# Patch pooling, scan-based token mixer and routed mixture-of-experts feed-forward block

A Trainium2 kernel in raw Bass, and a series of changes to it. Each change is traced through the code, then its result is given.

The kernel handles 64 images in pairs, with a loop iteration of 36 slots in which the feed-forward stage of one pair overlaps the mixer and patch pooling of later pairs. The sync engine loads image chunks into a ring of seven, stores results, and spreads each image's gates through `routed_gates_dram` into `gate_bc` and `alpha_bc`, which are broadcast over 128 partitions. Each image has 18 hidden tiles: ScalarE applies the Silu, GpSimd multiplies 12 tiles by `gate_bc` and 6 by `alpha_bc`, and VectorE forms the product and its low part. VectorE also runs the pooling sums and most of the statistics, scan arithmetic and routing, with TensorE multiplying into PSUM. In the main loop the order between engines, and much of it within one engine, is made by explicit semaphore counts, most of them derived from the image, pair or slot index.

## The inputs

The reference program's inputs, by name, type and shape:

~~~text
x: float32 [64, 12, 224, 224]
txt: float32 [64, 128, 192]
L0_tok_channel_weights: float32 [12, 192]
L0_attn_ln_g: float32 [192]
L0_attn_ln_b: float32 [192]
L0_attn_W_in: float32 [192, 384]
L0_attn_b_in: float32 [384]
L0_attn_W_conv: float32 [384, 1, 4]
L0_attn_b_conv: float32 [384]
L0_attn_W_xp: float32 [384, 208]
L0_attn_b_xp: float32 [208]
L0_attn_W_dt: float32 [384, 16]
L0_attn_b_dt: float32 [16]
L0_attn_W_us: float32 [16, 192]
L0_attn_b_us: float32 [192]
L0_attn_W_out: float32 [384, 192]
L0_attn_b_out: float32 [192]
L0_ffn_router_w: float32 [192, 8]
L0_ffn_w_gate: float32 [8, 192, 192]
L0_ffn_w_up: float32 [8, 192, 192]
L0_ffn_w_down: float32 [8, 192, 192]
L0_ffn_ws_gate: float32 [192, 768]
L0_ffn_ws_up: float32 [192, 768]
L0_ffn_ws_down: float32 [768, 192]
L0_ffn_sg_w: float32 [192, 1]
L0_ffn_sg_b: float32 [1]
~~~

## The kernel

This version passes the check below. Parts that the changes do not touch are left out, as marked.

~~~python
from contextlib import ExitStack
import concourse.bass as bass
from concourse import mybir
F32 = mybir.dt.float32
F32R = mybir.dt.float32r
U32 = mybir.dt.uint32
ALU = mybir.AluOpType
ACT = mybir.ActivationFunctionType
AX_X = mybir.AxisListType.X
P = 128
SLOTS = 36
RING = 7
CHUNKS = 21
FIRST_POOL = 13
PE_JOBS = {
    (0, 0): ("pool", 0), (2, 0): ("us01", 1), (2, 1): ("us2", 1), (3, 0): ("mixA", 0), (3, 1): ("mixC", 0),
    (4, 0): ("pool", 1), (4, 1): ("in0", 0), (5, 0): ("in1", 0), (5, 1): ("in2", 0),
    (6, 0): ("mlpA", 1), (6, 1): ("mlpC", 1), (7, 0): ("mixA", 1), (7, 1): ("mixC", 1),
    (8, 0): ("in0", 1), (8, 1): ("route", 1), (9, 0): ("act01", 0), (9, 1): ("act2", 0),
    (10, 0): ("in1", 1), (10, 1): ("in2", 1), (11, 1): ("gates", 1), (14, 1): ("act01", 1), (15, 0): ("act2", 1),
    (16, 1): ("dt", 0), (17, 0): ("ds", 0),
    (24, 0): ("us01", 0), (24, 1): ("us2", 0), (27, 0): ("mlpA", 0), (27, 1): ("mlpC", 0),
    (28, 1): ("route", 0), (31, 0): ("gates", 0),
}
TAIL = ("us01", "us2", "mlpA", "mlpC", "route", "gates")
def build(nc, x, txt, cw, ln_g, ln_b, W_in, b_in, W_conv, b_conv, W_xp, b_xp, W_dt, b_dt, W_us, b_us,
          W_out, b_out, router_w, w_gate, w_up, w_down, ws_gate, ws_up, ws_down, sg_w, sg_b, out):
    B, C, HW, _ = x.shape
    D = cw.shape[1]
    PATCH = 16
    G = HW // PATCH
    IMG = G * G
    L = out.shape[1]
    TM = L // 3
    E1 = W_in.shape[1]
    KE = E1 // P
    NST = W_dt.shape[1]
    NX = D + 2 * NST
    R = D - P
    NE = router_w.shape[1]
    RT = NE * w_gate.shape[2] // P
    ST = ws_gate.shape[1] // P
    T = RT + ST
    NP = B // 2
    CH = 2 * G * PATCH
    EPS = 1e-5
    assert 3 * TM == L and L - IMG == txt.shape[1] and 2 * T == SLOTS and NP >= 5 and C == 12
    x_rows = x.rearrange("b c h w -> (b c) h w")
    routed_gates_dram = nc.dram_tensor("routed_gates", [16, L], F32).ap()
    ctx = ExitStack()
    with ctx:
        def sb(name, shape, dt=F32):
            return ctx.enter_context(nc.sbuf_tensor(name, shape, dt))
        def sem(name):
            return ctx.enter_context(nc.semaphore(name))
# ... lines 56 to 73 left out
        lnb = sb("lnb", [P, 4])
        biota = sb("biota", [P, NE])
        khalf = sb("khalf", [32, L])
        power = sb("power", [P, 3])
# ... lines 78 to 111 left out
        gs = sb("gs", [9, L])
        gate_bc = sb("gate_bc", [P, NE, L])
        alpha_bc = sb("alpha_bc", [P, 2, L])
        hid = sb("hid", [P, 3, L])
        hid_hi = sb("hid_hi", [P, 3, L], F32R)
        hid_lo = sb("hid_lo", [P, 3, L], F32R)
        gb_flat = gate_bc[:, :, :].rearrange("p e l -> p (e l)")
        STG = 4 * D
# ... lines 120 to 129 left out
        wxpT = [xnf_flat[:, 0:E1], xnf_flat[0:R, E1:2 * E1]]
        al_flat = alpha_bc[:, :, :].rearrange("p b l -> p (b l)")
        uslT = [al_flat[:, 0:2 * P].rearrange("p (b c) -> p b c", b=2),
                al_flat[0:R, 2 * P:4 * P].rearrange("p (b c) -> p b c", b=2)]
# ... lines 134 to 143 left out
        GA, GC, BIN, BCV, BDT, BDS, SGB, MHI, MLO = 0, 1, 4, 7, 13, 14, 15, 16, 17
        USC, XPC = 18, 20
        gu = ctx.enter_context(nc.psum_tensor("gu", [P, 4, 512], F32))
        acc = ctx.enter_context(nc.psum_tensor("acc", [P, 3, 512], F32))
        misc = ctx.enter_context(nc.psum_tensor("misc", [P, 512], F32))
# ... lines 149 to 171 left out
        s_dup = sem("normalised_tail_doubled")
        s_mixhi, s_mixlo, s_mixc0, s_mixc = sem("mixA_hi_ready"), sem("mixA_lo_ready"), sem("mixC_hi_ready"), sem("mixC_ready")
        s_xin = sem("conv_input_ready")
        s_tap = sem("conv_taps")
        s_silu1 = sem("mixer_silu")
        s_acthi = sem("act_hi_ready")
        s_actlo = sem("act_lo_ready")
        s_yz = sem("yz_evacuated")
        s_hy = sem("h_plus_y")
        s_zs = sem("zs_ready")
        s_dtev = sem("dt_evacuated")
        s_dsev = sem("ds_evacuated")
        s_exp1, s_ln, s_exp2, s_tanh1, s_tanhk = (sem(n) for n in ("exp_az", "ln_w", "exp_half_dt", "tanh_half_dt", "tanh_half_kdt"))
        s_scan = sem("scan_chain")
        s_scan_w = sem("scan_w")
        s_dtdone = sem("dt_ready")
        s_kd = sem("kdt_ready")
        s_ab = sem("scan_inputs")
        s_usf = sem("us_float")
        s_ushi = sem("us_hi")
        s_uslo = sem("us_lo")
        s_hf = sem("hf_ready")
        s_statf = sem("mlp_stats_chain")
        s_mvf, s_rstdf_a, s_rstdf, s_normf, s_dupf = (sem(n) for n in ("mlp_mean_var", "mlp_variance_scaled", "mlp_rstd", "mlp_normalised",
                                                                  "mlp_normalised_doubled"))
        s_mlphi, s_mlplo, s_mlpc0, s_mlpc = sem("mlpA_hi_ready"), sem("mlpA_lo_ready"), sem("mlpC_hi_ready"), sem("mlpC_ready")
        s_lg = sem("logits_evacuated")
        s_gate = sem("gates_chain")
        s_diff = sem("logit_difference")
        s_gtanh = sem("gate_tanh")
        s_gt = sem("gates_token_major")
        s_gs = sem("gates_feature_major")
        s_gdram = sem("gates_in_dram")
        s_gbc = sem("routed_gates_loaded")
        s_abc = [sem(f"alpha_loaded{b}") for b in range(2)]
        s_g, s_u, s_sil, s_gated, s_hid, s_hi, s_lo, s_down = (sem(n) for n in (
            "gate_projected", "up_projected", "silu_done", "gated", "hidden_ready", "hidden_hi", "hidden_lo", "down_projected"))
        s_res1 = sem("result_half")
        s_res = sem("result_ready")
        s_out = sem("result_stored")
        SMALL_COUNT = 59
        block = ctx.enter_context(nc.Block())
        def wait(eng, s, value):
            if isinstance(value, int) and value <= 0:
                return
            eng.wait_ge(s, value)
        def parts(i):
            return dict(mlp=i >= 0, carry=i >= 1, mix=-1 <= i <= NP - 2, pool=i <= NP - 3)
        def iterations(eng, body, loop_to):
            for i in (-2, -1, 0):
                body(i, **parts(i))
            with eng.Fori(1, loop_to + 1) as i:
                body(i, **parts(1))
            for i in range(loop_to + 1, NP):
                body(i, **parts(i))
        FULL = NP - 3
        def job_at(slot, place, mlp, mix):
            job = PE_JOBS.get((slot, place))
            if job is None:
                return None
            name, b = job
            ahead = 0 if (name in TAIL and b == 1) else 1
            return (name, b, ahead) if (mlp if ahead == 0 else mix) else None
        def evacuated(name, beta, q):
            return {
                "pool": (s_tokens, beta + 1), "mixA": (s_mixlo, beta + 1), "mixC": (s_mixc, beta + 1),
                "in0": (s_xin, 3 * beta + 1), "in1": (s_xin, 3 * beta + 2), "in2": (s_xin, 3 * beta + 3),
                "act01": (s_yz, 2 * beta + 1), "act2": (s_yz, 2 * beta + 2), "dt": (s_dtev, q + 1), "ds": (s_dsev, q + 1),
                "us01": (s_hf, 2 * beta + 1), "us2": (s_hf, 2 * beta + 2), "mlpA": (s_mlplo, beta + 1),
                "mlpC": (s_mlpc, beta + 1), "route": (s_lg, beta + 1), "gates": (s_gs, beta + 1),
            }[name]
        ORDER = [(k, PE_JOBS[k]) for k in sorted(PE_JOBS)]
        PIECES = 17
        PIECE_LOADS = [16] * 6 + [32] * 6 + [16] * 5
        def piece_loaded(n):
            return sum(PIECE_LOADS[m] for m in range(n % 3, n + 1, 3))
        def piece_at(n):
            if n < 12:
                hi, lo = ((upA_hi, upA_lo), (upC_hi, upC_lo))[n // 6]
                k = n % 6
                at = {0: 0, 1: STG, 2: 4 * STG, 3: 2 * STG, 4: 3 * STG, 5: 5 * STG}[k]
                return hi[:, at:at + STG], lo[:, at:at + STG], STG
            tiles = 4 if n < 16 else 2
            t = 4 * (n - 12)
            return down[:, t:t + tiles, 0:D], down[:, t:t + tiles, D:2 * D], tiles * D
        def gate_col(t):
            return P * t if t < RT else 4 * STG + P * (t - RT)
        def up_col(t):
            return 2 * STG + P * t if t < RT else 5 * STG + P * (t - RT)
        @block.sync
        def _(sp):
            def load_chunk(q, c):
                tile, j = divmod(c, G // 2)
                for k in range(2):
                    row = PATCH * (2 * j + k)
                    sp.dma_start(ring[:, c % RING, HW * k:HW * (k + 1)],
                                 x_rows[bass.ds(2 * C * q + 8 * tile, 8), row:row + PATCH, :]).then_inc(s_chunk[c % RING], 16)
            def load_text(q, b):
                src = txt[bass.ds(2 * q + b, 1), :, :].rearrange("b t d -> (b t) d")
                cut = 2 * TM - IMG
                sp.dma_start(h[IMG - TM:TM, b, 1, :], src[0:cut, :]).then_inc(s_txt[b], 16)
                sp.dma_start(h[0:TM, b, 2, :], src[cut:cut + TM, :]).then_inc(s_txt[b], 16)
            def store(beta):
                wait(sp, s_res, beta + 1)
                dst = out[bass.ds(beta, 1), :, :].rearrange("b (m p) d -> p (b m) d", p=TM)
                sp.dma_start(dst, res[0:TM, :, :]).then_inc(s_out, 16)
            def spread_gates(beta, b, q):
                wait(sp, s_gs, beta + 1)
                if isinstance(beta, int) and beta == 0:
                    sp.wait_ge(s_stage_lo, PIECES)
                    sp.wait_ge(s_prep_w, 1)
                sp.dma_start(routed_gates_dram[0:NE + 1, :], gs[:, :]).then_inc(s_gdram, 16)
                wait(sp, s_gdram, 16 * (beta + 1))
                wait(sp, s_gated, T * (beta - 1))
                sp.dma_start(alpha_bc[:, b, :], routed_gates_dram[NE:NE + 1, :].broadcast_to([P, L])).then_inc(s_abc[b], 16)
                wait(sp, s_gated, T * (beta - 1) + RT)
                sp.dma_start(gate_bc[:, :, :].rearrange("p e l -> p (e l)"),
                             routed_gates_dram[0:NE, :].rearrange("(o e) l -> o (e l)", o=1).broadcast_to([P, NE * L])
                             ).then_inc(s_gbc, 16)
                wait(sp, s_gbc, 16 * (beta + 1))
                wait(sp, s_abc[b], 16 * (q + 1))
            def iteration(i, mlp, carry, mix, pool):
                more = pool and (not isinstance(i, int) or i <= NP - 4)
                if carry:
                    store(2 * i - 1)
                if mix:
                    wait(sp, s_hf, 2 * (2 * i + 1) + 2 if mlp else 0)
                    load_text(i + 1, 1)
                if mlp:
                    spread_gates(2 * i + 1, 1, i)
                for c in range(CHUNKS):
                    slot = FIRST_POOL + c
                    if mlp and slot == 21:
                        store(2 * i)
                    if mix and slot == 31:
                        spread_gates(2 * i + 2, 0, i + 1)
                    if pool and slot == 27:
                        if mix:
                            wait(sp, s_hf, 2 * (2 * i + 2) + 2)
                        load_text(i + 2, 0)
                    if pool and c + RING < CHUNKS:
                        wait(sp, s_pooled, CHUNKS * (i + 2) + c + 1)
                        load_chunk(i + 2, c + RING)
                    elif more and c + RING >= CHUNKS:
                        wait(sp, s_pooled, CHUNKS * (i + 2) + c + 1)
                        load_chunk(i + 3, c + RING - CHUNKS)
            for c in range(RING):
                load_chunk(0, c)
            pieces = []
            for part in range(2):
                for w, ws in ((w_gate, ws_gate), (w_up, ws_up)):
                    rows = slice(0, P) if part == 0 else slice(P, D)
                    pieces += [(part, w[0:4, rows, :].rearrange("e d n -> d e n")), (part, w[4:8, rows, :].rearrange("e d n -> d e n")),
                               (part, ws[rows, :])]
            wd = w_down.rearrange("e n d -> (e n) d")
            pieces += [(2, wd[4 * P * k:4 * P * (k + 1), :].rearrange("(t p) d -> p t d", p=P)) for k in range(3)]
            pieces += [(2, ws_down[0:4 * P, :].rearrange("(t p) d -> p t d", p=P)),
                       (2, ws_down[4 * P:6 * P, :].rearrange("(t p) d -> p t d", p=P))]
            for n, (part, src) in enumerate(pieces):
                wait(sp, s_stage_lo, n - 2)
                dst = stage[n % 3]
                if len(src.shape) == 3:
                    dst = dst[:, 0:src.shape[1] * D].rearrange("p (e n) -> p e n", n=D)
                if part == 1:
                    sp.dma_start(dst[0:R], src).then_inc(s_stage[n % 3], 16)
                    sp.dma_start(dst[R:P], src).then_inc(s_stage[n % 3], 16)
                else:
                    sp.dma_start(dst, src).then_inc(s_stage[n % 3], 16)
            iterations(sp, iteration, NP - 4)
            store(2 * NP - 1)
            wait(sp, s_out, 16 * 2 * NP)
        @block.gpsimd
        def _(pool):
            pool.memset(chan[:, :, :], 0.0).then_inc(s_zeroed, 1)
            pool.memset(woutf_st[:, :, :], 0.0).then_inc(s_zeroed, 1)
            pool.memset(bout_st, 0.0).then_inc(s_zeroed, 1)
            pool.memset(rt_st[:, :, :], 0.0).then_inc(s_zeroed, 1)
            pool.memset(ident[:, :], 0.0).then_inc(s_const_chain, 1)
            pool.wait_ge(s_const_chain, 1)
            pool.affine_select(out=ident[:, :], in_=ident[:, :], compare_op=ALU.not_equal, fill=1.0, base=0,
                               pattern=[[-1, P]], channel_multiplier=1).then_inc(s_const, 1)
            pool.memset(col[:, MHI:MHI + 1], 1.0).then_inc(s_const_chain, 1)
            pool.memset(col[:, MLO:MLO + 1], 1.0).then_inc(s_const_chain, 1)
            pool.wait_ge(s_const_chain, 3)
            pool.affine_select(out=col[:, MHI:MHI + 1], in_=col[:, MHI:MHI + 1], compare_op=ALU.is_ge, fill=0.0,
                               base=63, pattern=[[0, 1]], channel_multiplier=-1).then_inc(s_const_chain, 1)
            pool.affine_select(out=col[:, MLO:MLO + 1], in_=col[:, MLO:MLO + 1], compare_op=ALU.is_ge, fill=0.0,
                               base=-64, pattern=[[0, 1]], channel_multiplier=1).then_inc(s_const_chain, 1)
            pool.wait_ge(s_const_chain, 5)
            pool.affine_select(out=col[:, MHI:MHI + 1], in_=col[:, MHI:MHI + 1], compare_op=ALU.not_equal, fill=1.0,
                               base=-96, pattern=[[0, 1]], channel_multiplier=1).then_inc(s_const, 1)
            pool.affine_select(out=col[:, MLO:MLO + 1], in_=col[:, MLO:MLO + 1], compare_op=ALU.not_equal, fill=0.0,
                               base=-96, pattern=[[0, 1]], channel_multiplier=1).then_inc(s_const, 1)
            pool.iota(iota_i[:, :], pattern=[[-1, L]], base=L - 1, channel_multiplier=0).then_inc(s_const_chain, 1)
            pool.wait_ge(s_const_chain, 6)
            pool.tensor_copy(khalf[:, :], iota_i[0:32, :]).then_inc(s_const_chain, 1)
            pool.tensor_copy(biota[:, :], iota_i[:, L - NE:L]).then_inc(s_const_chain, 1)
            pool.wait_ge(s_const_chain, 8)
            pool.tensor_scalar(khalf[:, :], khalf[:, :], 0.5, None, ALU.mult).then_inc(s_const, 1)
            pool.tensor_scalar(biota[:, :], biota[:, :], -1.0, float(NE - 1), ALU.mult, ALU.add).then_inc(s_const, 1)
            pool.memset(power[:, :], -0.5).then_inc(s_const, 1)
            pool.memset(xin[:, :, 0:3], 0.0).then_inc(s_const, 1)
            def gate_step(i, s):
                n, b, t = SLOTS * i + s, s // T, s % T
                wait(pool, s_sil, n + 1)
                buf = hid[:, s % 3, :]
                if t == 0:
                    wait(pool, s_gbc, 16 * (2 * i + b + 1))
                if t < RT:
                    lo_e, hi_e = (P * t) // D, (P * t + P - 1) // D
                    if lo_e == hi_e:
                        pool.tensor_tensor(buf, buf, gate_bc[:, lo_e, :], ALU.mult).then_inc(s_gated, 1)
                    else:
                        pool.tensor_tensor(hid[0:64, s % 3, :], hid[0:64, s % 3, :], gate_bc[0:64, lo_e, :], ALU.mult)
                        wait(pool, s_gated, n)
                        pool.tensor_tensor(hid[64:P, s % 3, :], hid[64:P, s % 3, :], gate_bc[64:P, hi_e, :],
                                           ALU.mult).then_inc(s_gated, 1)
                        wait(pool, s_gated, n + 1)
                else:
                    if t == RT:
                        wait(pool, s_abc[b], 16 * (i + 1))
                    pool.tensor_tensor(buf, buf, alpha_bc[:, b, :], ALU.mult).then_inc(s_gated, 1)
            def rstd_of(beta, k, ready, done):
                wait(pool, ready, beta + 1)
                pool.tensor_tensor(rstd[0:TM, k, :], rstd[0:TM, k, :], power[0:TM, :], ALU.pow).then_inc(done, 1)
            def add_y(beta, b, k):
                wait(pool, s_yz, 2 * beta + k + 1)
                m = slice(0, 2) if k == 0 else slice(2, 3)
                pool.tensor_tensor(h[0:TM, b, m, :], h[0:TM, b, m, :], yz[0:TM, m, 0:D], ALU.add).then_inc(s_hy, 1)
                pool.tensor_copy(
                    zs[0:TM, m, :].rearrange("p m (k b n) -> p m k b n", k=2, b=2)[:, :, :, b, :],
                    yz[0:TM, m, D:NX].rearrange("p m (k n) -> p m k n", k=2)).then_inc(s_zs, 1)
            def iteration(i, mlp, carry, mix, pool_):
                for s in range(SLOTS):
                    if mlp:
                        gate_step(i, s)
                    if mix and s in (1, 5):
                        rstd_of(2 * i + 2 + (s == 5), int(s == 5), s_rstd_a, s_rstd)
                    if mlp and s == 4:
                        rstd_of(2 * i + 1, 3, s_rstdf_a, s_rstdf)
                    if mix and s == 25:
                        rstd_of(2 * i + 2, 2, s_rstdf_a, s_rstdf)
                    if mix and s in (10, 11):
                        add_y(2 * i + 2, 0, s - 10)
                    if mix and s in (15, 16):
                        add_y(2 * i + 3, 1, s - 15)
                    if mix and s == 19:
                        wait(pool, s_exp2, i + 2)
                        pool.tensor_tensor(sc[5], sc[0], sc[0], ALU.mult).then_inc(s_ab, 1)
                        wait(pool, s_dsev, i + 2)
                        pool.tensor_tensor(sc[2], sc[2], sc[0], ALU.mult).then_inc(s_ab, 1)
            iterations(pool, lambda i, mlp, carry, mix, pool: iteration(i, mlp, carry, mix, pool), FULL)
        @block.scalar
        def _(act):
            loads = []
            def load(dst, src):
                act.dma_start(dst, src, allow_slow_non_contiguous=True).then_inc(s_small, 16)
                loads.append(1)
            def column(ap):
                return ap.rearrange("(p o) -> p o", o=1)
# ... lines 432 to 438 left out
            for b in range(2):
                load(col[NST * b:NST * (b + 1), BDT:BDT + 1], column(b_dt))
                load(col[NST * b:NST * (b + 1), BDS:BDS + 1], column(b_xp[D:D + NST]))
            load(col[:, SGB:SGB + 1], sg_b.rearrange("(p o) -> p o", o=1).broadcast_to([P, 1]))
            load(col[:, USC:USC + 1], column(b_us[0:P]))
            load(col[0:R, USC + 1:USC + 2], column(b_us[P:D]))
# ... lines 445 to 459 left out
            load(bout_st[97:98, :], b_out.rearrange("(o d) -> o d", o=1))
            load(rt_st[:, 0, 0:NE], router_w[0:P, :])
            load(rt_st[:, 0, NE:NE + 1], sg_w[0:P, :])
            for half in range(2):
                load(rt_st[R * half:R * (half + 1), 1, 0:NE], router_w[P:D, :])
                load(rt_st[R * half:R * (half + 1), 1, NE:NE + 1], sg_w[P:D, :])
            for k, (first, rows) in enumerate(((0, range(8)), (8, range(4)), (0, range(4, 8)), (4, range(8)))):
                for n, r in enumerate(rows):
                    load(chan[PATCH * r:PATCH * (r + 1), k, :], cw[first + n:first + n + 1, :].broadcast_to([PATCH, D]))
            assert len(loads) == SMALL_COUNT, len(loads)
            for f in range(KE):
# ... lines 471 to 483 left out
            def evac_pool(beta, b):
                wait(act, s_job["pool"], beta + 1)
                wait(act, s_hf, 2 * beta - 2)
                act.activation(h[0:TM, b, 0, :], misc[0:TM, 0:D], ACT.Copy)
                act.activation(h[0:IMG - TM, b, 1, :], misc[0:IMG - TM, D:2 * D], ACT.Copy).then_inc(s_tokens, 1)
            def double_tail(beta, norm, done, dst):
                wait(act, norm, beta + 1)
                act.activation(dst[0:TM, :, D:2 * P], dst[0:TM, :, P:D], ACT.Copy).then_inc(done, 1)
            def evac_hi(beta, job, dst, done):
                wait(act, job, beta + 1)
                act.activation(dst, misc[:, 0:L], ACT.Copy).then_inc(done, 1)
            def evac_in(beta, e):
                k = 3 * beta + e
                wait(act, s_job["in"], k + 1)
                wait(act, s_actlo, k - 2)
                act.activation(xin[:, e, 3:3 + L], misc[:, 0:L], ACT.Identity,
                               bias=binf[:, e:e + 1])
                act.activation(conv[:, e, :], misc[:, 0:L], ACT.Identity, bias=bconv[:, e:e + 1],
                               scale=taps[:, e, 3:4]).then_inc(s_xin, 1)
            def silu_mix(beta, e):
                k = 3 * beta + e
                wait(act, s_tap, 3 * (k + 1))
                act.activation(xin[:, e, 3:3 + L], conv[:, e, :], ACT.Silu).then_inc(s_silu1, 1)
                if e == 0:
                    wait(act, s_job["act"], 2 * beta)
                act.activation(act_hi[:, e, :], conv[:, e, :], ACT.Silu).then_inc(s_acthi, 1)
            def evac_act(beta, k):
                wait(act, s_job["act"], 2 * beta + k + 1)
                if k == 0:
                    wait(act, s_zs, 2 * beta)
                    act.activation(yz[0:TM, 0:2, :], misc[0:TM, 0:2 * NX].rearrange("p (m n) -> p m n", m=2),
                                   ACT.Copy).then_inc(s_yz, 1)
                else:
                    act.activation(yz[0:TM, 2, :], misc[0:TM, 0:NX], ACT.Copy).then_inc(s_yz, 1)
            def scan_dt(q):
                wait(act, s_job["dt"], q + 1)
                act.activation(sc[0], misc[0:32, 0:L], ACT.Abs, bias=col[0:32, BDT:BDT + 1]).then_inc(s_exp1, 1)
                act.activation(sc[1], misc[0:32, 0:L], ACT.Relu, bias=col[0:32, BDT:BDT + 1]).then_inc(s_dtev, 1)
            def scan_ds(q):
                wait(act, s_job["ds"], q + 1)
                act.activation(sc[2], misc[0:32, 0:L], ACT.Identity, bias=col[0:32, BDS:BDS + 1]).then_inc(s_dsev, 1)
            def scan_exp(q):
                act.preload_act_table_set("natural_log_exp_and_others")
                wait(act, s_exp1, 2 * q + 1)
                act.activation(sc[0], sc[0], ACT.Exp, scale=-1.0).then_inc(s_exp1, 1)
                wait(act, s_scan_w, q + 1)
                act.activation(sc[4], sc[3], ACT.Ln).then_inc(s_ln, 1)
                wait(act, s_dtdone, q + 1)
                act.activation(sc[0], sc[4], ACT.Exp, scale=-0.5).then_inc(s_exp2, 1)
            def scan_tanh(q):
                wait(act, s_dtdone, q + 1)
                act.activation(sc[1], sc[4], ACT.Tanh, scale=0.5).then_inc(s_tanh1, 1)
                wait(act, s_kd, q + 1)
                act.activation(sc[3], sc[3], ACT.Tanh).then_inc(s_tanhk, 1)
            def us_hi(q):
                wait(act, s_usf, q + 1)
                act.activation(us[0:32, :], sc[1], ACT.Copy).then_inc(s_ushi, 1)
                act.activation(us[64:96, :], sc[1], ACT.Copy).then_inc(s_ushi, 1)
            def gate_tanh(beta):
                wait(act, s_diff, beta + 1)
                act.activation(gsc[0:TM, 1, :], gsc[0:TM, 0, :], ACT.Tanh, scale=-0.5)
                act.activation(gsc[0:TM, 2, :], logit[0:TM, :, NE], ACT.Tanh, scale=0.5,
                               bias=sgbh[0:TM, :]).then_inc(s_gtanh, 1)
            def evac_gates(beta):
                wait(act, s_job["gates"], beta + 1)
                wait(act, s_gdram, 16 * beta)
                act.activation(gs[:, :], misc[0:NE + 1, 0:L], ACT.Copy).then_inc(s_gs, 1)
            def hidden_hi(i, s):
                n = SLOTS * i + s
                wait(act, s_hid, n + 1)
                wait(act, s_down, n - 2)
                act.activation(hid_hi[:, s % 3, :], hid[:, s % 3, :], ACT.Copy).then_inc(s_hi, 1)
            def silu_step(i, s):
                n = SLOTS * i + s
                wait(act, s_g, n + 1)
                wait(act, s_lo, n - 2)
                act.activation(hid[:, s % 3, :], gu[:, 2 * (s % 2), 0:L], ACT.Silu).then_inc(s_sil, 1)
# ... lines 561 to 587 left out
            def iteration(i, mlp, carry, mix, pool):
                for s in range(SLOTS):
                    if mlp and (s > 0 or carry):
                        if s == 0:
                            hidden_hi(i - 1, SLOTS - 1)
                        else:
                            hidden_hi(i, s - 1)
                    if mlp:
                        silu_step(i, s)
                    if mix and s in (2, 6):
                        double_tail(2 * i + 2 + (s == 6), s_norm, s_dup, xn)
                    if mlp and s == 5:
                        double_tail(2 * i + 1, s_normf, s_dupf, xnf)
                    if mix and s == 26:
                        double_tail(2 * i + 2, s_normf, s_dupf, xnf)
                    if mix and s in (6, 7, 8):
                        silu_mix(2 * i + 2, s - 6)
                    if mix and s in (10, 12, 13):
                        silu_mix(2 * i + 3, (10, 12, 13).index(s))
                    evac(i, job_at(s, 0, mlp, mix))
                    if mix and s == 18:
                        scan_exp(i + 1)
                    if mix and s == 19:
                        scan_tanh(i + 1)
                    if mix and s == 23:
                        us_hi(i + 1)
                    if mlp and s == 10:
                        gate_tanh(2 * i + 1)
                    if mix and s == 30:
                        gate_tanh(2 * i + 2)
                    evac(i, job_at(s, 1, mlp, mix))
# ... lines 619 to 621 left out
        def _(dve):
            steps = [0]
            def chain(ins):
                steps[0] += 1
                ins.then_inc(s_prep_dve, 1)
                dve.wait_ge(s_prep_dve, steps[0])
# ... lines 628 to 677 left out
            def pool_chunk(q, c):
# ... lines 679 to 682 left out
                dve.tensor_reduce(pooled[:, tile, 2 * G * j:2 * G * (j + 1)],
                                  ring[:, c % RING, :].rearrange("p (t k) -> p t k", k=PATCH), AX_X,
                                  ALU.add).then_inc(s_pooled, 1)
            def settle(s, value):
                wait(dve, s, value)
                dve.memset(settled[:, :], 0.0)
            def stats_of(beta, b, k, src, chain_sem, aggregated, done, slope, offset):
                for m in range(3):
                    ins = dve.bn_stats(stats[0:TM, k, m, :], src[0:TM, b, m, :])
                ins.then_inc(chain_sem, 1)
                settle(chain_sem, beta + 1)
                for m in range(3):
                    ins = dve.bn_aggr(mv[0:TM, k, m, :], stats[0:TM, k, m, :])
# ... lines 696 to 698 left out
            def normalise(beta, b, k, src, dst, ready, done, own):
                wait(dve, ready, beta + 1)
                wait(dve, own, beta + 1)
                for m in range(3):
                    ins = dve.tensor_scalar(dst[0:TM, m, 0:D], src[0:TM, b, m, :], mv[0:TM, k, m, 0:1],
                                            rstd[0:TM, k, m:m + 1], ALU.subtract, ALU.mult)
                ins.then_inc(done, 1)
            def split_A(beta, hi_ready, hi, lo, done):
                wait(dve, hi_ready, beta + 1)
                dve.tensor_tensor(lo, misc[:, 0:L], hi.bitcast(F32), ALU.subtract).then_inc(done, 1)
            def split_C(beta, hi_ready, both, done):
                wait(dve, hi_ready, beta + 1)
                dve.tensor_tensor(both[64:P], misc[64:P, 0:L], both[64:P].bitcast(F32), ALU.subtract).then_inc(done, 1)
            def conv_taps(beta, e):
                k = 3 * beta + e
                wait(dve, s_xin, k + 1)
                for j in range(3):
                    if j:
                        wait(dve, s_tap, 3 * k + j)
                    dve.scalar_tensor_tensor(conv[:, e, :], xin[:, e, 2 - j:2 - j + L], taps[:, e, 2 - j:3 - j],
                                             conv[:, e, :], ALU.mult, ALU.add).then_inc(s_tap, 1)
            def act_lo_of(beta, e):
                wait(dve, s_acthi, 3 * beta + e + 1)
                dve.tensor_tensor(act_lo[:, e, :], xin[:, e, 3:3 + L], act_hi[:, e, :].bitcast(F32),
                                  ALU.subtract).then_inc(s_actlo, 1)
            def scan_1(q):
                wait(dve, s_exp1, 2 * q + 2)
                dve.tensor_scalar(sc[3], sc[0], 1.0, None, ALU.add).then_inc(s_scan_w, 1)
                wait(dve, s_ln, q + 1)
                base = 13 * q
                wait(dve, s_scan_w, q + 1)
                dve.scalar_tensor_tensor(sc[3], sc[3], -1.0, sc[0], ALU.add, ALU.subtract).then_inc(s_scan, 1)
                wait(dve, s_scan, base + 1)
                dve.tensor_tensor(sc[4], sc[4], sc[3], ALU.subtract).then_inc(s_scan, 1)
                wait(dve, s_scan, base + 2)
                dve.scalar_tensor_tensor(sc[4], sc[0], 0.69, sc[4], ALU.mult, ALU.max).then_inc(s_scan, 1)
                wait(dve, s_scan, base + 3)
                wait(dve, s_dtev, q + 1)
                dve.tensor_tensor(sc[4], sc[4], sc[1], ALU.add).then_inc(s_dtdone, 1)
                wait(dve, s_dtdone, q + 1)
                dve.tensor_tensor(sc[3], sc[4], khalf[:, :], ALU.mult).then_inc(s_kd, 1)
            def scan_2(q, part):
                base = 13 * q + 3
                if part == 0:
                    wait(dve, s_ab, 2 * q + 2)
                    dve.tensor_tensor_scan(sc[6], sc[5], sc[2], 0.0, ALU.mult, ALU.add).then_inc(s_scan, 1)
                    wait(dve, s_tanh1, q + 1)
                    wait(dve, s_tanhk, q + 1)
                    dve.tensor_scalar(sc[4], sc[1], 2.0, 1e-30, ALU.mult, ALU.max).then_inc(s_scan, 1)
                    wait(dve, s_scan, base + 2)
                    dve.scalar_tensor_tensor(sc[0], sc[3], 1.0, sc[4], ALU.add, ALU.mult).then_inc(s_scan, 1)
                    dve.scalar_tensor_tensor(sc[1], sc[1], 1.0, sc[2], ALU.add, ALU.mult).then_inc(s_scan, 1)
                elif part == 1:
                    wait(dve, s_scan, base + 3)
                    dve.reciprocal(sc[0], sc[0]).then_inc(s_scan, 1)
                elif part == 2:
                    wait(dve, s_scan, base + 4)
                    dve.scalar_tensor_tensor(sc[1], sc[3], 2.0, sc[1], ALU.mult, ALU.mult).then_inc(s_scan, 1)
                    wait(dve, s_scan, base + 5)
                    dve.tensor_tensor(sc[4], sc[4], sc[0], ALU.mult).then_inc(s_scan, 1)
                    wait(dve, s_scan, base + 6)
                    dve.tensor_tensor(sc[1], sc[1], sc[0], ALU.mult).then_inc(s_scan, 1)
                    wait(dve, s_scan, base + 7)
                    dve.scalar_tensor_tensor(sc[3], sc[3], -1.0, sc[4], ALU.add, ALU.mult).then_inc(s_scan, 1)
                else:
                    wait(dve, s_scan, base + 9)
                    dve.tensor_tensor(sc[3], sc[3], sc[6], ALU.mult).then_inc(s_scan, 1)
                    wait(dve, s_scan, base + 10)
                    dve.tensor_tensor(sc[1], sc[1], sc[3], ALU.subtract).then_inc(s_usf, 1)
            def us_lo(q):
                wait(dve, s_ushi, 2 * q + 1)
                dve.tensor_tensor(us[32:64, :], sc[1], us[0:32, :].bitcast(F32), ALU.subtract).then_inc(s_uslo, 1)
            def evac_us(beta, b, k):
                wait(dve, s_job["us"], 2 * beta + k + 1)
                wait(dve, s_hy, 2 * beta + k + 1)
                m = slice(0, 2) if k == 0 else slice(2, 3)
                n = 2 if k == 0 else 1
                dve.tensor_tensor(hf[0:TM, b, m, :], misc[0:TM, 0:n * D].rearrange("p (m d) -> p m d", m=n),
                                  h[0:TM, b, m, :], ALU.add).then_inc(s_hf, 1)
            def evac_route(beta):
                wait(dve, s_job["route"], beta + 1)
                dve.tensor_copy(lg[0:TM, :, :], misc[0:TM, 0:96].rearrange("p (m n) -> p m n", m=3)).then_inc(s_lg, 1)
            GCH = 8
            def gates_1(beta):
                base = GCH * beta
                wait(dve, s_lg, beta + 1)
                dve.tensor_tensor(logit[0:TM, :, :], lg[0:TM, :, 0:16], lg[0:TM, :, 16:32], ALU.add).then_inc(s_gate, 1)
                settle(s_gate, base + 1)
                for m in range(3):
                    ins = dve.max(top[0:TM, m, :], logit[0:TM, m, 0:NE])
                ins.then_inc(s_gate, 1)
                wait(dve, s_gate, base + 2)
                dve.tensor_tensor(gsc[0:TM, 0, :], top[0:TM, :, 1], top[0:TM, :, 0], ALU.subtract).then_inc(s_diff, 1)
                for m in range(3):
                    ins = dve.max_index(topi[0:TM, m, :], top[0:TM, m, :], logit[0:TM, m, 0:NE])
                ins.then_inc(s_gate, 1)
                wait(dve, s_gate, base + 3)
                dve.tensor_copy(topf[0:TM, :, :], topi[0:TM, :, :]).then_inc(s_gate, 1)
                wait(dve, s_gate, base + 4)
                for r in range(2):
                    ins = dve.tensor_tensor(pick[0:TM, r, :, :],
                                            biota[0:TM, :].unsqueeze(1).broadcast_to([TM, 3, NE]),
                                            topf[0:TM, :, r:r + 1].broadcast_to([TM, 3, NE]), ALU.is_equal)
                ins.then_inc(s_gate, 1)
            def gates_2(beta):
                base = GCH * beta + 5
                wait(dve, s_gtanh, beta + 1)
                g = gsc[0:TM, :, :]
                dve.tensor_scalar(g[:, 3, :], g[:, 1, :], 0.5, 0.5, ALU.mult, ALU.add)
                dve.tensor_scalar(g[:, 4, :], g[:, 1, :], -0.5, 0.5, ALU.mult, ALU.add)
                dve.tensor_scalar(g[:, 5, :], g[:, 2, :], -0.5, 0.5, ALU.mult, ALU.add)
                dve.tensor_scalar(gt[0:TM, :, NE], g[:, 2, :], 0.5, 0.5, ALU.mult, ALU.add).then_inc(s_gate, 1)
                wait(dve, s_gate, base + 1)
                dve.tensor_tensor(g[:, 6, :], g[:, 3, :], g[:, 5, :], ALU.mult)
                dve.tensor_tensor(g[:, 7, :], g[:, 4, :], g[:, 5, :], ALU.mult).then_inc(s_gate, 1)
                wait(dve, s_gate, base + 2)
                for r in range(2):
                    ins = dve.tensor_tensor(pick[0:TM, r, :, :], pick[0:TM, r, :, :],
                                            g[:, 6 + r, :].unsqueeze(2).broadcast_to([TM, 3, NE]), ALU.mult)
                ins.then_inc(s_gate, 1)
                wait(dve, s_gate, base + 3)
                dve.tensor_tensor(gt[0:TM, :, 0:NE], pick[0:TM, 0, :, :], pick[0:TM, 1, :, :], ALU.add).then_inc(s_gt, 1)
            def hidden(i, s):
                n = SLOTS * i + s
                wait(dve, s_u, n + 1)
                wait(dve, s_gated, n + 1)
                dve.tensor_tensor(hid[:, s % 3, :], gu[:, 2 * (s % 2) + 1, 0:L], hid[:, s % 3, :], ALU.mult).then_inc(s_hid, 1)
            def hidden_lo(i, s):
                n = SLOTS * i + s
                wait(dve, s_hi, n + 1)
                wait(dve, s_down, n - 2)
                dve.tensor_tensor(hid_lo[:, s % 3, :], hid[:, s % 3, :], hid_hi[:, s % 3, :].bitcast(F32),
                                  ALU.subtract).then_inc(s_lo, 1)
            def result(beta, b):
                wait(dve, s_down, T * (beta + 1))
                wait(dve, s_out, 16 * beta)
                dve.tensor_tensor(res[0:TM, :, :], acc[0:TM, :, 0:D], hf[0:TM, b, :, :], ALU.add).then_inc(s_res1, 1)
                wait(dve, s_res1, beta + 1)
                dve.tensor_tensor(res[0:TM, :, :], acc[0:TM, :, D:2 * D], res[0:TM, :, :], ALU.add).then_inc(s_res, 1)
# ... lines 838 to 927 left out
        def _(pe):
            def mm(dst, w, m, start, stop):
                return nc.tensor.matmul(dst, w, m, start=start, stop=stop)
# ... lines 931 to 981 left out
            def transposes(src, at):
                for m in range(3):
                    last = nc.tensor.transpose(misc[:, TM * m:TM * (m + 1)], src[0:TM, m, at:at + P], ident[0:TM, 0:TM])
                return last
            def job(i, name, b, ahead):
# ... lines 987 to 1045 left out
                elif name == "gates":
                    wait(pe, s_gt, beta + 1)
                    for m in range(3):
                        last = nc.tensor.transpose(misc[0:NE + 1, TM * m:TM * (m + 1)], gt[0:TM, m, :], ident[0:TM, 0:TM])
                    last.then_inc(s_job["gates"], 1)
            def place(i, s, k, mlp, mix):
# ... lines 1052 to 1066 left out
            def iteration(i, mlp, carry, mix, pool):
                for s in range(SLOTS):
                    if mlp:
                        up_step(i, s)
                    place(i, s, 0, mlp, mix)
                    if mlp and s >= 2:
                        down_step(i, s - 2)
                    if carry and s < 2:
                        down_step(i - 1, SLOTS - 2 + s)
                    place(i, s, 1, mlp, mix)
                if isinstance(i, int) and i == -1:
                    pe.wait_ge(s_stage_lo, PIECES)
# ... lines 1079 to 1081 left out
_OUT = ((64, 324, 192), "float32")
_INS = ["x", "txt", "L0_tok_channel_weights"] + ["L0_attn_" + n for n in (
    "ln_g", "ln_b", "W_in", "b_in", "W_conv", "b_conv", "W_xp", "b_xp", "W_dt", "b_dt", "W_us", "b_us", "W_out", "b_out")] + [
    "L0_ffn_" + n for n in ("router_w", "w_gate", "w_up", "w_down", "ws_gate", "ws_up", "ws_down", "sg_w", "sg_b")]
def kernel(**inputs):
# ... lines 1087 to 1092 left out
    for name in _INS:
        a = _np.ascontiguousarray(inputs[name])
        arrays[f"in_{name}_dram"] = a
        args.append(nc.dram_tensor(f"in_{name}_dram", a.shape, _mybir.dt.from_np(a.dtype), kind="ExternalInput").ap())
    shape = (inputs["x"].shape[0],) + _OUT[0][1:]
    result = nc.dram_tensor("out_0_dram", shape, _mybir.dt.from_np(_np.dtype(_OUT[1])), kind="ExternalOutput").ap()
# ... lines 1099 to 1102 left out
~~~

## The check

Each version is built for the chip and then run in the instruction-level simulator with its race detector on. The run must end, and the outputs must be finite and agree with the reference within bounds. A version can fail by a data race (a PSUM bank conflict among them), a semaphore race, a deadlock, NaN or inf, wrong values, a read of memory that it has not written, or a refusal by the build. The simulator fills memory that was never written with NaN and refuses most reads of bytes that still belong to an earlier tile.

## Change 1, to the kernel above

This one passes the check and is taken as given; a later change starts from it.

~~~diff
--- before.py
+++ after.py
@@ -275,21 +275,18 @@
                 wait(sp, s_res, beta + 1)
                 dst = out[bass.ds(beta, 1), :, :].rearrange("b (m p) d -> p (b m) d", p=TM)
                 sp.dma_start(dst, res[0:TM, :, :]).then_inc(s_out, 16)
-            def spread_gates(beta, b, q):
-                wait(sp, s_gs, beta + 1)
+            def spread_gates(beta, b):
                 if isinstance(beta, int) and beta == 0:
                     sp.wait_ge(s_stage_lo, PIECES)
                     sp.wait_ge(s_prep_w, 1)
+                wait(sp, s_gs, beta + 1)
+                wait(sp, s_gated, T * (beta - 1) + RT)
                 sp.dma_start(routed_gates_dram[0:NE + 1, :], gs[:, :]).then_inc(s_gdram, 16)
                 wait(sp, s_gdram, 16 * (beta + 1))
-                wait(sp, s_gated, T * (beta - 1))
-                sp.dma_start(alpha_bc[:, b, :], routed_gates_dram[NE:NE + 1, :].broadcast_to([P, L])).then_inc(s_abc[b], 16)
-                wait(sp, s_gated, T * (beta - 1) + RT)
                 sp.dma_start(gate_bc[:, :, :].rearrange("p e l -> p (e l)"),
                              routed_gates_dram[0:NE, :].rearrange("(o e) l -> o (e l)", o=1).broadcast_to([P, NE * L])
                              ).then_inc(s_gbc, 16)
-                wait(sp, s_gbc, 16 * (beta + 1))
-                wait(sp, s_abc[b], 16 * (q + 1))
+                sp.dma_start(alpha_bc[:, b, :], routed_gates_dram[NE:NE + 1, :].broadcast_to([P, L])).then_inc(s_gbc, 16)
             def iteration(i, mlp, carry, mix, pool):
                 more = pool and (not isinstance(i, int) or i <= NP - 4)
                 if carry:
@@ -298,13 +295,13 @@
                     wait(sp, s_hf, 2 * (2 * i + 1) + 2 if mlp else 0)
                     load_text(i + 1, 1)
                 if mlp:
-                    spread_gates(2 * i + 1, 1, i)
+                    spread_gates(2 * i + 1, 1)
                 for c in range(CHUNKS):
                     slot = FIRST_POOL + c
                     if mlp and slot == 21:
                         store(2 * i)
                     if mix and slot == 31:
-                        spread_gates(2 * i + 2, 0, i + 1)
+                        spread_gates(2 * i + 2, 0)
                     if pool and slot == 27:
                         if mix:
                             wait(sp, s_hf, 2 * (2 * i + 2) + 2)
@@ -376,7 +373,7 @@
                 wait(pool, s_sil, n + 1)
                 buf = hid[:, s % 3, :]
                 if t == 0:
-                    wait(pool, s_gbc, 16 * (2 * i + b + 1))
+                    wait(pool, s_gbc, 32 * (2 * i + b + 1))
                 if t < RT:
                     lo_e, hi_e = (P * t) // D, (P * t + P - 1) // D
                     if lo_e == hi_e:
@@ -388,8 +385,6 @@
                                            ALU.mult).then_inc(s_gated, 1)
                         wait(pool, s_gated, n + 1)
                 else:
-                    if t == RT:
-                        wait(pool, s_abc[b], 16 * (i + 1))
                     pool.tensor_tensor(buf, buf, alpha_bc[:, b, :], ALU.mult).then_inc(s_gated, 1)
             def rstd_of(beta, k, ready, done):
                 wait(pool, ready, beta + 1)
~~~

## Change 2, to the kernel above

~~~diff
--- before.py
+++ after.py
@@ -288,8 +288,7 @@
                 sp.dma_start(gate_bc[:, :, :].rearrange("p e l -> p (e l)"),
                              routed_gates_dram[0:NE, :].rearrange("(o e) l -> o (e l)", o=1).broadcast_to([P, NE * L])
                              ).then_inc(s_gbc, 16)
-                wait(sp, s_gbc, 16 * (beta + 1))
-                wait(sp, s_abc[b], 16 * (q + 1))
+                sp.dma_start(alpha_bc[:, b, :], routed_gates_dram[NE:NE + 1, :].broadcast_to([P, L])).then_inc(s_gbc, 16)
             def iteration(i, mlp, carry, mix, pool):
                 more = pool and (not isinstance(i, int) or i <= NP - 4)
                 if carry:
~~~

The change replaces the two closing waits of `spread_gates` with a second load of `alpha_bc[:, b, :]` that also increments `s_gbc` by 16. Two things are to be checked: whether both writes of `alpha_bc[:, b, :]` are ordered against each other and against the reads in `gate_step`, and whether `s_gbc` at `16 * (2 * i + b + 1)` proves that image's `gate_bc` has landed.

`spread_gates` still issues `alpha_bc[:, b, :]` with `s_abc[b]`, then waits on `s_gated`, issues the `gate_bc` load, and now issues a second copy into the same `alpha_bc[:, b, :]`. For image 0 the two `s_gated` values are 18·(0 - 1) = -18 and -18 + 12 = -6, so `wait` returns at once for both. Between the two alpha copies SP waits for nothing; `s_abc[0]` has no waiter there. Both sit on SP's queue, but the Trainium skill's page "DMA: Bandwidth & Descriptors" says that two DMAs through one engine and queue are not ordered in their writes. Two writes of the same bytes are therefore unordered, on the first image.

Both copies carry the same row, so this collision alone leaves the same values. The count can harm a chip: `s_gbc` now gains 32 per image while `gate_step` still waits for 16·(2·i + b + 1). Image 1's wait of 32 can be met by image 0's loads alone, whether or not its own `gate_bc` has arrived. The overlapping writes come first, being issued while image 0's gates are still being spread.

Verdict: it fails with a data race.

Result: the version failed with a data race.

~~~text
RaceCondition: Single-core race (core 0)
WRITE(alpha_bc) without proper synchronization with prior op WRITE(alpha_bc) that updates alpha_loaded0 to 16, but this WRITE only waited on alpha_loaded0 >= 0. Both are SDMA packets (numbered per (queue, engine) ring, over the whole run, in the order their producers registered them): prior is packets on HWDGE queue of SP (qSPDynamicHW) engines 0,1,2,3,4,5,6,7,8,9,10,11,12,13,14,15 (#122 on engine 0); current is packets on HWDGE queue of SP (qSPDynamicHW) engines 0,1,2,3,4,5,6,7,8,9,10,11,12,13,14,15 (#124 on engine 0): same ring (engine 0), but no packet from #122 up to (not including) #124 c [cut]
[cut]
~~~

## Change 3, on top of change 1

This one passes the check and is taken as given; a later change starts from it.

~~~diff
--- before.py
+++ after.py
@@ -202,8 +202,7 @@
         s_gt = sem("gates_token_major")
         s_gs = sem("gates_feature_major")
         s_gdram = sem("gates_in_dram")
-        s_gbc = sem("routed_gates_loaded")
-        s_abc = [sem(f"alpha_loaded{b}") for b in range(2)]
+        s_gbc = sem("gates_loaded")
         s_g, s_u, s_sil, s_gated, s_hid, s_hi, s_lo, s_down = (sem(n) for n in (
             "gate_projected", "up_projected", "silu_done", "gated", "hidden_ready", "hidden_hi", "hidden_lo", "down_projected"))
         s_res1 = sem("result_half")
~~~

## Change 4, on top of change 3

~~~diff
--- before.py
+++ after.py
@@ -737,8 +737,8 @@
                     wait(dve, s_ab, 2 * q + 2)
                     dve.tensor_tensor_scan(sc[6], sc[5], sc[2], 0.0, ALU.mult, ALU.add).then_inc(s_scan, 1)
                     wait(dve, s_tanh1, q + 1)
+                    dve.tensor_scalar(sc[4], sc[1], 2.0, 1e-30, ALU.mult, ALU.max).then_inc(s_scan, 1)
                     wait(dve, s_tanhk, q + 1)
-                    dve.tensor_scalar(sc[4], sc[1], 2.0, 1e-30, ALU.mult, ALU.max).then_inc(s_scan, 1)
                     wait(dve, s_scan, base + 2)
                     dve.scalar_tensor_tensor(sc[0], sc[3], 1.0, sc[4], ALU.add, ALU.mult).then_inc(s_scan, 1)
                     dve.scalar_tensor_tensor(sc[1], sc[1], 1.0, sc[2], ALU.add, ALU.mult).then_inc(s_scan, 1)
@@ -777,7 +777,7 @@
                 base = GCH * beta
                 wait(dve, s_lg, beta + 1)
                 dve.tensor_tensor(logit[0:TM, :, :], lg[0:TM, :, 0:16], lg[0:TM, :, 16:32], ALU.add).then_inc(s_gate, 1)
-                settle(s_gate, base + 1)
+                wait(dve, s_gate, base + 1)
                 for m in range(3):
                     ins = dve.max(top[0:TM, m, :], logit[0:TM, m, 0:NE])
                 ins.then_inc(s_gate, 1)
~~~

The change moves the `s_tanhk` wait in `scan_2` below the `tensor_scalar` that writes `sc[4]`, and replaces `settle` with a plain wait on `s_gate` in `gates_1`. Two things are to be checked: whether every earlier read of `sc[4]` is ordered before that write without `s_tanhk`, and whether `s_gate` at `base + 1` makes `logit` complete for `dve.max` without the `settled` memset.

In `scan_1` the last instruction, `dve.tensor_tensor(sc[3], sc[4], khalf[:, :], ALU.mult)`, reads `sc[4]` and increments `s_kd`. ScalarE's `scan_tanh` increments `s_tanh1` after waiting only for `s_dtdone`, which belongs to the instruction before that read; it waits for `s_kd` only ahead of the increment of `s_tanhk`. The write of `sc[4]` in `scan_2` now follows `s_ab` and `s_tanh1`. The Pool side of `s_ab` rests on `s_exp2` and `s_dsev`, and neither rests on `s_kd`. At q = 0 the iteration is i = -1, where `mlp` is off, so no hidden-tile handshake carries the order either. The write is proven to follow `s_dtdone`, one instruction short of the `khalf` read: a write after an unsynchronised read.

The Trainium skill's PSUM page calls VectorE's queue strict FIFO, and a whole `tensor_tensor_scan` stands between, so a chip is unlikely to lose the value; the check demands a semaphore.

In `gates_1`, `s_gate` gains 8 per image, and 8·beta + 1 needs the increment of the `logit` add itself. The plain wait orders `dve.max`, and the memset writes only `settled`. That place holds.

Verdict: it fails with a data race.

Result: the version failed with a data race.

~~~text
RaceCondition: Single-core race (core 0)
WRITE(xn) without proper synchronization with prior op READ(xn) which is DVE instruction #161, but this WRITE is only synchronized with DVE instructions through #160.
Prior Instruction I-3376 : DVE TensorTensor wait:S[dt_ready]>=1 out=[dt.float32@xn_set:[[768, 32], [1, 324]]] in=[dt.float32@xn_set+324:[[768, 32], [1, 324]], dt.float32@khalf_set:[[324, 32], [1, 324]]] op=AluOpType.mult  update:S[kdt_ready]++1
[cut]
~~~

## Change 5, to the kernel above

~~~diff
--- before.py
+++ after.py
@@ -388,8 +388,6 @@
                                            ALU.mult).then_inc(s_gated, 1)
                         wait(pool, s_gated, n + 1)
                 else:
-                    if t == RT:
-                        wait(pool, s_abc[b], 16 * (i + 1))
                     pool.tensor_tensor(buf, buf, alpha_bc[:, b, :], ALU.mult).then_inc(s_gated, 1)
             def rstd_of(beta, k, ready, done):
                 wait(pool, ready, beta + 1)
~~~

The change removes the `s_abc[b]` wait that `gate_step` made at `t == RT`, before its first multiply by `alpha_bc[:, b, :]`. Two things are to be checked: whether the load of `alpha_bc[:, b, :]` has landed before those multiplies through the waits that remain, and whether the `s_gated` waits in `spread_gates` still keep each later load of `alpha_bc` behind the reads of its old contents.

SP issues the load of `alpha_bc[:, b, :]` first and the load of `gate_bc` after it, on the same queue. Both have 128 partitions at the destination and a 128-fold broadcast source, so each is split over all 16 DMA engines. The Trainium skill's page "DMA: Bandwidth & Descriptors" states that descriptors of a ring are consumed in order and that an engine's semaphore increment lands only after every earlier write from that engine. `gate_step` waits at `t == 0` for `s_gbc` at 16·(2·i + b + 1). Each image posts exactly 16 there, and SP waits for that sum before leaving `spread_gates`, so the count cannot be filled by a later image. All 16 engines have then also finished the earlier alpha writes. The multiplies at t = 12 to 17 come after this wait.

The alpha load of image beta waits for `s_gated` at 18·(beta - 1). Buffer b last held image beta - 2, whose final read is tile 17, and that tile's increment makes the count 18·(beta - 2) + 18. Every tile still increments `s_gated` once, so the reads of the old contents end before the load is issued.

Verdict: it passes the check.

Result: the version passed the check.
